# A change to a kernel

A Trainium2 kernel in raw Bass. Each change is traced through the code before it is run; then its result is given, and at the end why.

## The inputs

From the reference program:

~~~python
kernel_name = 'mk_prb_d1_jaxref_r8_c0c512'
~~~

The reference program's inputs, by name, type and shape:

~~~text
L0_attn_hidden_states: float32 [2, 512, 512]
L0_attn_qkv_w: float32 [12288, 512]
L0_attn_out_w: float32 [512, 4096]
L0_attn_gate_w: float32 [4096, 512]
L0_attn_norm_w: float32 [4096]
L0_ffn_W_base: float32 [512, 512]
L0_ffn_b_base: float32 [512]
L0_ffn_W_router: float32 [8, 512]
L0_ffn_A: float32 [8, 16, 512]
L0_ffn_B: float32 [8, 512, 16]
~~~

## The kernel

This version passes the check below. Parts that the changes do not touch are left out, as marked.

~~~python
from contextlib import ExitStack
import concourse.bass as bass
from concourse import mybir
F32 = mybir.dt.float32
F32R = mybir.dt.float32r
ALU = mybir.AluOpType
ACT = mybir.ActivationFunctionType
AX = mybir.AxisListType
P = 128
BATCH, SEQ, HID = 2, 512, 512
HEADS, D = 32, 128
KC = HID // P
TB = SEQ // P
# ... lines 14 to 16 left out
EXPERTS, RANK, TOP_K = 8, 16, 2
ER = EXPERTS * RANK
# ... lines 19 to 21 left out
SGS = HEADS // 4
STEPS = 8
UNITS = 8
V1, V2, QK1, QK2, G23, QK3, QK0, G01 = range(UNITS)
LAST = -UNITS
NEXT = UNITS
EV = {LAST + QK0: -1, V1: 0, V2: 1, QK1: 2, QK2: 3, QK3: 4, QK0: 5}
HEAD_OF = {LAST + QK0: 0, QK1: 1, QK2: 2, QK3: 3, QK0: 4}
# ... lines 30 to 33 left out
ROW = {"p": 0, "r": 0, "q": 1, "x": 1}
COL = {"p": 0, "r": 1, "q": 0, "x": 1}
BANK_AT = {(0, 0): "p", (0, 1): "r", (1, 0): "q", (1, 1): "x"}
# ... lines 37 to 42 stand in the diff
        return
# ... lines 44 to 49 stand in the diff
    return 32 * (5 * g + (k // 2 + 2))
def weights_in(g, i):
# ... lines 52 to 56 left out
def build(nc, x, w_chunks, norm_w, a_router, b_base, slopes, out):
    x_tok = x.rearrange("b (t p) c -> p (b t) c", p=P)
    out_tok = out.rearrange("b (t p) c -> p (b t) c", p=P)
    near_dram = nc.dram_tensor("near_dram", (HEADS, P, 2 * P), F32, kind="Internal").ap()
    keys_dram = nc.dram_tensor("keys_dram", (2, P, D // 32, 64), F32, kind="Internal").ap()
    hw_dram = nc.dram_tensor("hw_dram", (P, NTB * P), F32, kind="Internal").ap()
    ctx = ExitStack()
    with ctx:
        def sb(name, shape, dt=F32, at=ctx):
            return at.enter_context(nc.sbuf_tensor(name, shape, dt))
        def bank(name, n=1):
            return ctx.enter_context(nc.psum_tensor(name, [P, n, 512], F32))
        def sem(name):
            return ctx.enter_context(nc.semaphore(name))
# ... lines 71 to 83 left out
        xs = sb("xs", [P, SEQ])
        ys = sb("ys", [P, SEQ])
        tanh_g = sb("tanh_g", [P, 4, SEQ])
        sum_sq = sb("sum_sq", [P, BATCH, SEQ])
# ... lines 88 to 107 stand in the diff
            x_t = sb("x_t", [P, KC, BATCH, SEQ], at=before)
            diff = sb("diff", [P, 2 * P], at=before)
            ar = sb("ar", [P, KC, ER + EXPERTS], at=before)
            b12_hi = sb("b12_hi", [P, 2, SEQ], F32R, before)
            b12_lo = sb("b12_lo", [P, 2, SEQ], F32R, before)
            first_hi = sb("first_hi", [P, 2, 4, 256], F32R, before)
            first_lo = sb("first_lo", [P, 2, 4, 256], F32R, before)
            sb("between", [P, 480], at=before)
            h_keep = sb("h_keep", [P, NTB, ER + EXPERTS], at=before)
            rank, hot1, hot2, sm = (sb(f"sm{i}", [P, NTB, EXPERTS], at=before) for i in range(4))
            top1, top2, pick, gap = (sb(f"sm1_{i}", [P, NTB], at=before) for i in range(4))
# ... lines 119 to 125 stand in the diff
                for b in range(BATCH):
                    v_hi[r, b] = sb(f"v_hi{r}{b}", [P, 2, 256], F32R, within)
                    v_lo[r, b] = sb(f"v_lo{r}{b}", [P, 2, 256], F32R, within)
                    v_01[r, b] = sb(f"v_01{r}{b}", [P, 2, 256], at=within)
                    v_3[r, b] = sb(f"v_3{r}{b}", [P, 256], at=within)
            p_hi = sb("p_hi", [P, 2, HALF], F32R, within)
            p_lo = sb("p_lo", [P, 2, HALF], F32R, within)
            p_odd = sb("p_odd", [P, 2, P], at=within)
# ... lines 134 to 142 left out
            k_fade_now = sb("k_fade_now", [P, 2, 4], at=within)
# ... lines 144 to 158 left out
        side = bank("side")[:, 0, :]
# ... lines 160 to 165 left out
        x_in = [sem(f"x_in{t}") for t in range(NTB)]
        slope_in, norm_in, ar_in = sem("slope_in"), sem("norm_in"), sem("ar_in")
        raw_in = [sem(f"raw_in{i}") for i in range(2)]
        near_out, near_in, fade_in, hw_out, bias_in, stored = (
            sem(n) for n in ("near_out", "near_in", "fade_in", "hw_out", "bias_in", "stored"))
        y_in = [[sem(f"y_in{b}{u}") for u in range(2)] for b in range(BATCH)]
        bias_done = [[sem(f"bias_done{b}{u}") for u in range(2)] for b in range(BATCH)]
        consts, diff_made, near_made, ln = sem("consts"), sem("diff_made"), sem("near_made"), sem("ln")
        pow_ready, pow_done, xn_ready, turned = sem("pow_ready"), sem("pow_done"), sem("xn_ready"), sem("turned")
        xh_done, xl_done, xt_done = sem("xh_done"), sem("xl_done"), sem("xt_done")
        first_whi, first_qlo, first_wlo, first_ready = sem("first_whi"), sem("first_qlo"), sem("first_wlo"), sem("first_ready")
        first_silu, first_high, first_low, first_gate = sem("first_silu"), sem("first_high"), sem("first_low"), sem("first_gate")
        t1_made, t2_made, t3_made, t4_made = sem("t1_made"), sem("t2_made"), sem("t3_made"), sem("t4_made")
        t_hi_done, t_lo_done = sem("t_hi_done"), sem("t_lo_done")
        h_ready, h_kept, route, route_act, hw_done = sem("h_ready"), sem("h_kept"), sem("route"), sem("route_act"), sem("hw_done")
        hw_turned, hwt_done = sem("hw_turned"), sem("hwt_done")
        combos, wohi, wolo = sem("combos"), sem("wohi"), sem("wolo")
        whi = {j: sem(f"whi{j}") for j in range(1, 5)}
        wlo = {j: sem(f"wlo{j}") for j in range(1, 5)}
        m_done = {m: sem(f"m{m}_done") for m in range(1, 8)}
        m1_copied, u2_made, u2_copied, u3_copied = sem("m1_copied"), sem("u2_made"), sem("u2_copied"), sem("u3_copied")
        c22_made, c12_made = sem("c22_made"), sem("c12_made")
        silued = {c: sem(f"silued_{c}") for c in "pqrx"}
        high = {c: sem(f"high_{c}") for c in "pqrx"}
# ... lines 190 to 197 stand in the diff
        hwhi_done, hwlo_done, bthi_done, btlo_done = sem("hwhi_done"), sem("hwlo_done"), sem("bthi_done"), sem("btlo_done")
        rms_ready, result_done, scaled = sem("rms_ready"), sem("result_done"), sem("scaled")
        e_ready, e_added, part_done = sem("e_ready"), sem("e_added"), sem("part_done")
        root_done = [sem(f"root_done{b}") for b in range(BATCH)]
        last_out, last_done = sem("last_out"), sem("last_done")
# ... lines 203 to 213 left out
        def _(sp):
# ... lines 215 to 223 left out
            def load_near(head):
                at_least(sp, odd_masked, 2 * head)
                at_least(sp, masked, 2 * head)
                sp.dma_start(table[:], near_dram[bass.ds(head, 1)].rearrange("a p n -> (a p) n")).then_inc(near_in, 16)
            def load_fade(head):
# ... lines 229 to 242 stand in the diff
                sp.dma_start(acc[:, t, :], x_tok[:, t, :]).then_inc(x_in[t], 16)
            load_rows(0, 0, 3)
            for t in range(TB, NTB):
                sp.dma_start(acc[:, t, :], x_tok[:, t, :]).then_inc(x_in[t], 16)
# ... lines 247 to 262 left out
            def body(g, first=False, final=False):
# ... lines 264 to 268 left out
                move_keys(g, 1)
                load_near(4 * g + 1)
                unit_taken(g, QK1)
                load_rows(0, 20 * g + 8, 20 * g + 9)
# ... lines 273 to 279 stand in the diff
                    sp.dma_start(hw_dram, hw_t).then_inc(hw_out, 16)
                sp.wait_ge(wolo, 2 * g + 1)
                load_rows(0, 20 * g + 15, 20 * g + 16)
                unit_taken(g, G23)
                if final:
                    load_base(1, FFN_W[0], FFN_W[2])
                else:
# ... lines 287 to 297 stand in the diff
                load_rows(0, 20 * g + 18, 20 * g + 19)
                unit_taken(g, QK0)
                if final:
                    load_base(1, FFN_W[1], FFN_W[3])
                else:
# ... lines 303 to 310 stand in the diff
                    load_v(0, 0, 20 * g + 21, 20 * g + 31, 3)
# ... lines 312 to 314 left out
                    load_fade(4 * g + 4)
            body(0, first=True)
            with sp.Fori(1, SGS - 1) as g:
                body(g)
# ... lines 319 to 328 stand in the diff
                    if t >= 2:
                        for c in "pq":
                            sp.wait_ge(free[c], unit(SGS - 1, G01) + 1)
# ... lines 332 to 341 left out
        def _(pool):
# ... lines 343 to 347 left out
            pool.memset(ident[:], 0.0).then_inc(consts, 1)
# ... lines 349 to 380 left out
            def body(g, first=False, final=False):
# ... lines 382 to 412 left out
                def add_square(s):
                    if first and s < 0:
                        return
                    N = STEPS * g + s
# ... lines 417 to 550 left out
        def _(act):
            for t in (1, 3):
                act.dma_start(acc[:, t, :], x_tok[:, t, :]).then_inc(x_in[t], 16)
            act.preload_act_table_set("exp_and_others")
            def copy(out_, in_, **kw):
                return act.activation(out_, in_, ACT.Copy, **kw)
            def units(g):
                def copy_m1(i):
# ... lines 559 to 561 left out
                    copy(xs[:], bp).then_inc(m1_copied, 1)
                def copy_u2(i):
# ... lines 564 to 566 left out
                    copy(ys[:], bq).then_inc(u2_copied, 1)
                def copy_u3(i):
                    n = unit(g, i)
                    act.wait_ge(m_done[7], n + 1)
                    copy(xs[:], bq).then_inc(u3_copied, 1)
# ... lines 572 to 577 left out
                def before(i, b):
                    return STEPS * g + 2 * (HEAD_OF[i] - 1) + b + 1
                def silu(i, c):
                    b = COL[c]
                    made(i, c)
                    if i == V1:
                        at_least(act, att_ready, STEPS * (g - 1) + 4 * ROW[c] + 2 + b + 1)
                        to, of = v_01[ROW[c], b][:, :, :].rearrange("p t n -> p (t n)"), banks[c]
                    elif i == V2:
# ... lines 587 to 593 stand in the diff
                    act.activation(to, of, ACT.Silu).then_inc(silued[c], 1)
                def whole(i, c):
                    b = COL[c]
                    if i == V2:
                        made(i, c)
                        at_least(act, att_ready, STEPS * (g - 1) + 4 * ROW[c] + 2 + b + 1)
# ... lines 600 to 619 left out
                def gate(i, c):
# ... lines 621 to 623 left out
                    act.activation(tanh_g[:, 2 * ROW[c] + COL[c], :], banks[c], ACT.Tanh, scale=0.5).then_inc(free[c], 1)
# ... lines 625 to 635 left out
            def body(g, first=False, final=False):
                copy_m1_, copy_u2, copy_u3, silu_, whole_, hi_, gate_, weight = units(g)
                def copy_m1(i):
                    if first and i == V2:
                        act.wait_ge(route, 1)
                        act.activation(gap[:], gap[:], ACT.Tanh, scale=0.5).then_inc(route_act, 1)
# ... lines 642 to 654 left out
                def hw_high():
                    act.wait_ge(raw_in[0], raw_full(g, RAW_OF[QK3]) + 16)
                    act.wait_ge(att_ready, STEPS * g + 4)
                    copy(hw_hi[:], raw[0][:, :, :].rearrange("p a n -> p (a n)")).then_inc(hwhi_done, 1)
                def bt_high():
                    act.wait_ge(raw_in[0], raw_full(g, RAW_OF[QK3]) + 32)
                    act.wait_ge(att_ready, STEPS * g + 4)
                    copy(bt_hi[:], raw[0][:, 0:2, :].rearrange("p a n -> p (a n)")).then_inc(bthi_done, 1)
                def scale_part(t):
                    act.wait_ge(root_done[1], 1)
                    act.wait_ge(acc_done, 16 * g + TB + t + 1)
                    copy(acc[:, TB + t, :], acc[:, TB + t, :], scale=rs[:, 1, TB + t:TB + t + 1]).then_inc(scaled, 1)
                def out_weight(k):
                    act.wait_ge(raw_in[0], raw_full(g, RAW_WO[k]) + (32 if final and k == 1 else 0))
# ... lines 669 to 671 left out
                    copy(wo_hi[:, :, :].rearrange("p a n -> p (a n)"), raw[0][:, :, :].rearrange("p a n -> p (a n)")).then_inc(wohi, 1)
                def probs(s):
                    N = STEPS * g + s
                    act.wait_ge(odd_masked, N + 1)
                    act.wait_ge(masked, N + 1)
                    at_least(act, att_ready, N)
# ... lines 678 to 687 stand in the diff
                    at_least(act, cross_ready, N)
                    copy(state_hi[:], side[:, HALF:HALF + D]).then_inc(shi_done, 1)
                def squares(s):
                    if first and s < 0:
                        return
                    N = STEPS * g + s
                    act.wait_ge(att_whole, N + 1)
                    at_least(act, summed, N)
                    act.activation(square[:], att, ACT.Square).then_inc(squared, 1)
                def gated_hi(s):
                    if first and s < 0:
                        return
                    N = STEPS * g + s
                    act.wait_ge(gated_done, N + 1)
                    at_least(act, out_ready, 16 * g + G_FREE[s] if s >= 0 else 16 * g - 16 + G_FREE[s])
                    copy(g_hi[G_AT[s]][:], att, scale=norm_now[:, s // 2 % 4:s // 2 % 4 + 1]).then_inc(ghi_done, 1)
                if final:
                    weight(V2, 4)
                    gate(LAST + G01, "r")
# ... lines 707 to 714 stand in the diff
                    silu(V1, "x")
# ... lines 716 to 772 left out
                    weight(G23, 2)
# ... lines 774 to 780 stand in the diff
                    gated_hi(2)
                    silu(QK2, "x")
# ... lines 783 to 788 stand in the diff
                    weight(QK3, 3)
# ... lines 790 to 814 left out
                    copy_u3(QK3)
                    state_high(4)
                    weight(G01, 1)
# ... lines 818 to 825 stand in the diff
                    silu(QK3, "q")
# ... lines 827 to 836 left out
                    keys(6)
                    copy_u2(QK0)
                    gated_hi(5)
# ... lines 840 to 848 stand in the diff
                    squares(7)
                    copy_u2(G01)
                    copy_u3(G01)
# ... lines 852 to 858 left out
                gate(LAST + G01, "r")
# ... lines 860 to 867 stand in the diff
                silu(V1, "x")
# ... lines 869 to 925 left out
                weight(G23, 2)
# ... lines 927 to 933 stand in the diff
                gated_hi(2)
                silu(QK2, "x")
# ... lines 936 to 941 stand in the diff
                weight(QK3, 3)
# ... lines 943 to 965 left out
                copy_u3(QK3)
                state_high(4)
                weight(G01, 1)
# ... lines 969 to 976 stand in the diff
                silu(QK3, "q")
# ... lines 978 to 987 left out
                keys(6)
# ... lines 989 to 992 left out
                state_high(6)
# ... lines 994 to 1003 stand in the diff
                weight(NEXT + V1, 1)
# ... lines 1005 to 1023 left out
            copy_m1, copy_u2, copy_u3, silu, whole, hi, gate, weight = units(0)
            act.wait_ge(diff_made, 2)
            def nears(heads):
                for h in heads:
                    act.activation(near[h // 16][:, h % 16, :], diff[:], ACT.Exp, scale=SLOPES[h]).then_inc(near_made, 1)
            def turned_in(t):
                return turn[t % 4].rearrange("p (c n) -> p c n", c=KC)
            def tokens_hi(t):
                tok = slice(t % TB * P, t % TB * P + P)
                act.wait_ge(turned, t + 1)
                if t < TB:
                    copy(b_hi[:, 0:2, :, tok].rearrange("p a c n -> p (a c) n"), turned_in(t)).then_inc(xh_done, 1)
                else:
                    copy(b12_hi[:, :, tok], turned_in(t)[:, 0:2, :])
                    copy(b_hi[:, 2, :, tok], turned_in(t)[:, 2:4, :]).then_inc(xh_done, 1)
            def tokens_whole(t):
                act.wait_ge(xl_done, t + 1)
                copy(x_t[:, :, t // TB, t % TB * P:t % TB * P + P], turned_in(t)).then_inc(xt_done, 1)
# ... lines 1042 to 1127 left out
        def _(dve):
# ... lines 1129 to 1172 left out
            def body(g, first=False, final=False):
# ... lines 1174 to 1186 left out
                def take_fades():
                    if first:
                        dve.wait_ge(near_made, HEADS + 2)
# ... lines 1190 to 1204 stand in the diff
                    dve.wait_ge(near_in, 16 * (4 * g + s // 2) + 16)
                    at_least(dve, att_ready, N)
                    dve.tensor_tensor(p_odd[:], score[:, :, HALF:HALF + P], table[:, 0:P].unsqueeze(1).to_broadcast([P, 2, P]),
                                      ALU.mult).then_inc(odd_masked, 1)
                    dve.tensor_tensor(score[:, :, 0:HALF], score[:, :, 0:HALF], table[:].unsqueeze(1).to_broadcast([P, 2, HALF]),
                                      ALU.mult).then_inc(masked, 1)
                def probs_lo(s):
                    dve.wait_ge(phi_done, STEPS * g + s + 1)
                    dve.tensor_tensor(p_lo[:], score[:, :, 0:HALF], p_hi[:].bitcast(F32), ALU.subtract).then_inc(plo_done, 1)
                    if first and s == 0:
                        two_best()
                def state_low(s):
                    dve.wait_ge(shi_done, STEPS * g + s + 1)
                    dve.tensor_tensor(state_lo[:], side[:, HALF:HALF + D], state_hi[:].bitcast(F32), ALU.subtract).then_inc(slo_done, 1)
                def fade_cross(s):
# ... lines 1220 to 1225 stand in the diff
                    dve.wait_ge(att_ready, N + 1)
                    dve.wait_ge(cross_made, N + 1)
                    dve.tensor_tensor(att[:, HALF:], att[:, HALF:], cross[:], ALU.add).then_inc(att_whole, 1)
                def gate_att(s):
                    if first and s < 0:
                        return
                    dve.wait_ge(squared, STEPS * g + s + 1)
# ... lines 1233 to 1240 left out
                def gated_lo(s):
                    if first and s < 0:
                        return
                    dve.wait_ge(ghi_done, STEPS * g + s + 1)
# ... lines 1245 to 1338 left out
                if final:
# ... lines 1340 to 1370 left out
                    state_low(1)
# ... lines 1372 to 1378 stand in the diff
                    add_cross(1)
                    gate_att(1)
                    mask(2)
# ... lines 1382 to 1391 stand in the diff
                    gate_att(2)
# ... lines 1393 to 1396 left out
                    turn_keys(4)
# ... lines 1398 to 1427 left out
                    make_c12(QK3)
# ... lines 1429 to 1435 stand in the diff
                    fade_cross(5)
# ... lines 1437 to 1441 left out
                    turn_keys(7)
# ... lines 1443 to 1519 left out
                state_low(1)
# ... lines 1521 to 1527 stand in the diff
                add_cross(1)
                gate_att(1)
                mask(2)
# ... lines 1531 to 1540 stand in the diff
                gate_att(2)
# ... lines 1542 to 1545 left out
                turn_keys(4)
# ... lines 1547 to 1576 left out
                make_c12(QK3)
# ... lines 1578 to 1584 stand in the diff
                fade_cross(5)
# ... lines 1586 to 1590 left out
                turn_keys(7)
# ... lines 1592 to 1698 left out
        def _(pe):
# ... lines 1700 to 1706 left out
            def product(g, i, m, by_token=False, base=False):
# ... lines 1708 to 1723 left out
                if by_token:
                    for t in range(2):
                        tok = slice((2 * pair + t) * P, (2 * pair + t + 1) * P)
                        for kc in range(2):
                            mm = three(banks[b][:, t * 256:t * 256 + 256], hi[:, kc, tok], lo[:, kc, tok],
                                       w_hi[kc][:, wi, :], w_lo[kc][:, wi, :], fresh and t == 0 and kc == 0, kc == 1)
                else:
                    for kc in range(2):
                        w = slice(kc * P, kc * P + P)
                        mm = three(banks[b], w_hi[i % 2][:, wi, w], w_lo[i % 2][:, wi, w], hi[:, kc, :], lo[:, kc, :],
                                   fresh and kc == 0, kc == 1)
                mm.then_inc(m_done[m], 1)
            def body(g, first=False, final=False):
                def prod(i, *ms):
                    for m in ms:
                        if first and i == V1:
                            if m == 5:
                                pe.wait_ge(first_gate, 3)
                            if m == 7 or m == 4:
                                pe.wait_ge(t_lo_done, 3 if m == 7 else 4)
                        product(g, i, m, by_token=i in (V1, V2) or (final and i >= QK0), base=final and i >= QK0)
                def scores(s, with_state=False):
                    N = STEPS * g + s
                    b, n = s % 2, unit(g, UNIT_OF_HEAD[s // 2])
                    for c in ("p", "q") if b == 0 else ("r", "x"):
                        at_least(pe, free[c], n + 1)
                    if first and s == 0:
                        pe.wait_ge(h_kept, 3)
                    at_least(pe, plo_done, N)
                    for a in range(2):
                        pe.matmul(score[:, a, HALF:HALF + P], k_all[b][:, a * HALF + P:a * HALF + HALF], q_odd[b][:, a, :],
# ... lines 1755 to 1760 stand in the diff
                    mm.then_inc(scored, 1)
                def head_cols(s):
                    return slice(s // 2 % 2 * D, s // 2 % 2 * D + D)
                def state(s):
                    N, b, r = STEPS * g + s, s % 2, s // 4
                    pe.wait_ge(k_faded, N + 1)
                    at_least(pe, cross_made, N)
# ... lines 1768 to 1770 left out
                    for t in range(2):
                        mm = pe.matmul(side[:, HALF:HALF + D], keys_t[:, t, :], v_01[r, b][:, t, head_cols(s)], start=t == 0, stop=t == 1,
                                       skip_group_check=True)
                    mm.then_inc(state_made, 1)
                def inter(s):
                    N, b = STEPS * g + s, s % 2
                    pe.wait_ge(slo_done, N + 1)
                    three(side[:, 0:HALF], state_hi[:], state_lo[:], q_hi[b][:, HALF:], q_lo[b][:, HALF:], True, True).then_inc(cross_ready, 1)
                def attend(s):
                    N = STEPS * g + s
                    b, r = s % 2, s // 4
                    pe.wait_ge(odd_masked, N + 1)
                    pe.wait_ge(plo_done, N + 1)
# ... lines 1784 to 1794 left out
                    for a in range(2):
                        part(a, v_hi, p_lo)
                        mm = part(a, v_lo, p_hi, True)
                    mm.then_inc(att_ready, 1)
                def turn_hw(b):
                    pe.wait_ge(hw_done, b + 1)
                    at_least(pe, hwt_done, b)
                    for t in range(TB):
                        mm = pe.transpose(outp[:, t * P:t * P + P], h_keep[:, b * TB + t, 0:ER], ident[:])
                    mm.then_inc(hw_turned, 1)
                def output(*ts):
                    for t in ts:
                        if first and t < 0:
                            if t >= -2:
                                turn_hw(t + 2)
                            continue
                        if first and t == 0:
                            pe.wait_ge(hwt_done, 2)
                        pair, b = t // NTB % 2, t // TB % 2
                        pe.wait_ge(glo_done, STEPS * g + {(0, 0): 3, (0, 1): 4, (1, 0): 7, (1, 1): 0 if t < 0 else 8}[pair, b])
                        pe.wait_ge(wolo, 2 * g + pair + (1 if t >= 0 else -1))
                        last = t - 12 if final else -1
                        to = last_bank[last] if last >= 0 else outp
                        if last < 1:
                            at_least(pe, acc_done, 16 * g + t)
                        elif last == 1:
                            pe.wait_ge(glo_done, STEPS * SGS)
                        elif last == 2:
                            pe.wait_ge(e_added, 1)
                        else:
                            pe.wait_ge(e_added, 2)
                        tok = slice(t % TB * P, t % TB * P + P)
                        for cols in (slice(0, 256), slice(256, HID)) if last == TB - 1 else (slice(0, HID),):
                            if cols.start:
                                pe.wait_ge(free["q"], unit(g, G01) + 1)
                                to = bq
                            for h in range(2):
                                s = (2 * pair + h) * 2 + b
                                mm = three(to[:, cols], g_hi[G_AT[s]][:, tok], g_lo[G_AT[s]][:, tok], wo_hi[:, h, cols], wo_lo[:, h, cols],
                                           h == 0, h == 1)
                            mm.then_inc(out_ready if last < 0 else last_out, 1)
                def more_experts(u):
# ... lines 1837 to 1839 left out
                    for t in range(2):
                        mm = expert(score[:, u, t * 256:t * 256 + 256], TB + 2 * u + t, 1, t == 0)
                    mm.then_inc(e_ready, 1)
                def rms(b, n):
                    pe.wait_ge(summed, STEPS * SGS - 1 + b)
                    pe.wait_ge(cross_made, STEPS * SGS)
                    if n == 1:
                        pe.wait_ge(pow_ready, 4)
                    for t in range(TB):
                        mm = pe.matmul(side[:, TB * b + t:TB * b + t + 1], sum_sq[:, b, t * P:t * P + P], ones[:],
                                       start=True, stop=True, skip_group_check=True)
                    mm.then_inc(rms_ready, 1)
                if final:
# ... lines 1853 to 1881 left out
                    scores(3)
# ... lines 1883 to 1890 stand in the diff
                    attend(3)
                    prod(G23, 7)
                    output(2)
                    prod(G23, 5)
                    output(3)
# ... lines 1896 to 1914 left out
                    output(7)
# ... lines 1916 to 1920 left out
                    prod(QK0, 4)
# ... lines 1922 to 1930 stand in the diff
                    attend(7)
                    more_experts(1)
                    output(10)
# ... lines 1934 to 1936 left out
                    output(11)
# ... lines 1938 to 1973 left out
                scores(3)
# ... lines 1975 to 1982 stand in the diff
                attend(3)
                prod(G23, 7)
                output(2)
                prod(G23, 5)
                output(3)
# ... lines 1988 to 2006 left out
                output(7)
# ... lines 2008 to 2011 left out
                attend(6)
# ... lines 2013 to 2021 stand in the diff
                attend(7)
                output(10)
                prod(G01, 5, 7)
                output(11)
                prod(G01, 4, 2, 3)
            def turn_tokens(t):
# ... lines 2028 to 2030 left out
                for c in range(KC):
                    mm = pe.transpose(turn[t % 4][:, c * P:(c + 1) * P], acc[:, t, c * P:(c + 1) * P], ident[:])
                mm.then_inc(turned, 1)
            def router(t):
                pe.wait_ge(xt_done, max(t, TB + t // 3) + 1)
                at = t % 3 * (ER + EXPERTS)
                for kc in range(KC):
                    mm = pe.matmul(routed[t // 3][:, at:at + ER + EXPERTS], x_t[:, kc, t // TB, t % TB * P:t % TB * P + P], ar[:, kc, :],
                                   start=t % 3 == 0 and kc == 0, stop=kc == KC - 1, skip_group_check=True)
                mm.then_inc(h_ready, 1)
            def first_rows(r, b):
# ... lines 2042 to 2045 left out
                for kc in range(KC):
                    w = slice(kc % 2 * P, kc % 2 * P + P)
                    at = 2 * (r % 2) + kc // 2
# ... lines 2049 to 2054 left out
                    mm = three(first_bank[r], first_hi[:, r // 2, at, w], first_lo[:, r // 2, at, w], hi, lo, kc == 0, kc == KC - 1)
                mm.then_inc(first_ready, 1)
            def first_head():
                def q(half, w_, b_, first, last):
                    tok = slice(256 * half, 256 * half + 256)
                    for kc in range(KC):
                        w = slice(kc % 2 * P, kc % 2 * P + P)
                        mm = pe.matmul(bp[:, tok], w_[:, 0, kc // 2, w], b_[:, kc // 2, kc % 2, tok], start=first and half == 0 and kc == 0,
                                       stop=last and kc == KC - 1, skip_group_check=True)
                    return mm
                def k(w_, b_, first, last):
                    for kc in range(KC):
                        w = slice(kc % 2 * P, kc % 2 * P + P)
                        mm = pe.matmul(bq, w_[:, 0, 2 + kc // 2, w], b_[:, kc // 2, kc % 2, :], start=first and kc == 0,
# ... lines 2069 to 2077 left out
                for half in range(2):
                    pe.wait_ge(xl_done, 2 * half + 2)
                    mm = q(half, first_hi, b_lo, False, half == 1)
# ... lines 2081 to 2146 left out
~~~

## The check

Each version is built for the chip and then run in the instruction-level simulator with its race detector on. The run must end, and the outputs must be finite and agree with the reference within bounds. A version can fail by a data race, a semaphore race, a deadlock, NaN or inf, wrong values, a read of memory that it has not written, or a refusal by the build. The simulator fills memory that was never written with NaN and refuses most reads of bytes that still belong to an earlier tile.

## Change 1, to the kernel above

~~~diff
--- before.py
+++ after.py
@@ -37,6 +37,8 @@
 HALF = 2 * P
 G_AT = (0, 1, 2, 0, 2, 1, 0, 2)
 G_FREE = (-4, 0, 0, 4, 4, 8, 8, 12)
+MOVED = (0, 1, 3, 4, 5, 7)
+TURNED = (2, 6)
 SLOPES = tuple(2.0 ** (-8.0 / HEADS * (h + 1)) * (1.0 - 1 / (32 - 1 + 1e-5) + 1e-5) for h in range(HEADS))
 def at_least(eng, sem, value):
     if isinstance(value, int) and value <= 0:
@@ -44,6 +46,8 @@
     eng.wait_ge(sem, value)
 def unit(g, i):
     return UNITS * g + i
+def turned_by_pe(g, s):
+    return len(TURNED) * g + TURNED.index(s)
 def ev(g, i):
     return 6 * g + EV[i]
 def raw_full(g, k):
@@ -88,20 +92,20 @@
         square = sb("square", [P, SEQ])
         table = sb("table", [P, HALF])
         fade = sb("fade", [P, HALF])
-        k_blocks = sb("k_blocks", [P, HALF])
         keys_t = sb("keys_t", [P, 2, D])
         state_hi = sb("state_hi", [P, D], F32R)
         state_lo = sb("state_lo", [P, D], F32R)
-        cross = sb("cross", [P, HALF])
+        cross = k_blocks = sb("cross", [P, HALF])
+        ident = sb("ident", [P, P])
         q_hi, q_lo, k_hi, k_lo, q_odd, k_all, y = ([None] * BATCH for _ in range(7))
         for b in range(BATCH):
             with ExitStack() as within:
-                q_hi[b] = sb(f"q_hi{b}", [P, SEQ], F32R, within)
-                q_lo[b] = sb(f"q_lo{b}", [P, SEQ], F32R, within)
                 k_hi[b] = sb(f"k_hi{b}", [P, 2, P], F32R, within)
                 k_lo[b] = sb(f"k_lo{b}", [P, 2, P], F32R, within)
                 q_odd[b] = sb(f"q_odd{b}", [P, 2, P], at=within)
                 k_all[b] = sb(f"k_all{b}", [P, SEQ], at=within)
+                q_hi[b] = sb(f"q_hi{b}", [P, SEQ], F32R, within)
+                q_lo[b] = sb(f"q_lo{b}", [P, SEQ], F32R, within)
             y[b] = sb(f"y{b}", [P, TB, HID])
             sb(f"past_y{b}", [P, 2 * P])
         with ExitStack() as before:
@@ -119,7 +123,6 @@
             stats = sb("stats", [P, NTB, 6], at=before)
             mean_var = sb("mean_var", [P, NTB, 2], at=before)
             norm = sb("norm", [P, HEADS], at=before)
-            ident = sb("ident", [P, P], at=before)
         with ExitStack() as within:
             v_hi, v_lo, v_01, v_3 = ({} for _ in range(4))
             for r in range(2):
@@ -190,8 +193,9 @@
         free = {c: sem(f"free_{c}") for c in "pqrx"}
         scored, odd_masked, masked, phi_done, plo_done = (
             sem(n) for n in ("scored", "odd_masked", "masked", "phi_done", "plo_done"))
-        k_turned, keys_out, keys_in, k_faded, fades_now, state_made, shi_done, slo_done = (
-            sem(n) for n in ("k_turned", "keys_out", "keys_in", "k_faded", "fades_now", "state_made", "shi_done", "slo_done"))
+        k_turned, blocks_turned, k_faded, fades_now, state_made, shi_done, slo_done = (
+            sem(n) for n in ("k_turned", "blocks_turned", "k_faded", "fades_now", "state_made", "shi_done", "slo_done"))
+        keys_out, keys_in = ({s: sem(f"{n}{s}") for s in MOVED} for n in ("keys_out", "keys_in"))
         cross_ready, cross_made, att_whole = sem("cross_ready"), sem("cross_made"), sem("att_whole")
         att_ready, squared, summed, gated_done = sem("att_ready"), sem("squared"), sem("summed"), sem("gated_done")
         ghi_done, glo_done, out_ready, acc_done = sem("ghi_done"), sem("glo_done"), sem("out_ready"), sem("acc_done")
@@ -229,14 +233,20 @@
                 at_least(sp, cross_made, 2 * head)
                 sp.dma_start(fade[:], near_dram[bass.ds(head, 1), 0:1].rearrange("a p n -> (a p) n").to_broadcast([P, HALF])).then_inc(fade_in, 16)
             def move_keys(g, s):
-                sp.wait_ge(k_turned, STEPS * g + s + 1)
+                sp.wait_ge(blocks_turned, STEPS * g + s + 1)
                 for i in range(D // 32):
-                    sp.dma_start(keys_dram[s % 2, :, i, :].rearrange("(j t) n -> t j n", j=4),
-                                 k_blocks[32 * i:32 * i + 32, :].rearrange("t (j n) -> t j n", j=4)).then_inc(keys_out, 16)
-                sp.wait_ge(keys_out, 64 * (STEPS * g + s + 1))
+                    sp.dma_start(keys_dram[MOVED.index(s) % 2, :, i, :].rearrange("(j t) n -> t j n", j=4),
+                                 k_blocks[32 * i:32 * i + 32, :].rearrange("t (j n) -> t j n", j=4)).then_inc(keys_out[s], 16)
+                sp.wait_ge(keys_out[s], 64 * g + 64)
                 at_least(sp, state_made, STEPS * g + s)
                 for a in range(2):
-                    sp.dma_start(keys_t[:, a, :].rearrange("p (i c) -> p i c", c=32), keys_dram[s % 2, :, :, 32 * a:32 * a + 32]).then_inc(keys_in, 16)
+                    sp.dma_start(keys_t[:, a, :].rearrange("p (i c) -> p i c", c=32), keys_dram[MOVED.index(s) % 2, :, :, 32 * a:32 * a + 32]).then_inc(keys_in[s], 16)
+            def load_y(u, b):
+                sp.wait_ge(scored if u == 0 else cross_ready, STEPS * SGS - 1 + b)
+                if b == 1:
+                    sp.wait_ge(blocks_turned, STEPS * SGS)
+                for t in (2 * u, 2 * u + 1):
+                    sp.dma_start(y[b][:, t, :], x_tok[:, b * TB + t, :]).then_inc(y_in[b][u], 16)
             def unit_taken(g, i):
                 sp.wait_ge(wlo[3], unit(g, i) + 1)
             for t in (0, 2):
@@ -273,7 +283,6 @@
                 load_fade(4 * g + 1)
                 unit_taken(g, QK2)
                 load_rows(1, 20 * g + 13, 20 * g + 17)
-                move_keys(g, 2)
                 move_keys(g, 3)
                 if first:
                     sp.wait_ge(hwt_done, 2)
@@ -287,11 +296,13 @@
                     load_rows(1, 20 * g + 20, 20 * g + 22)
                 load_near(4 * g + 2)
                 move_keys(g, 4)
-                load_fade(4 * g + 2)
+                if not final:
+                    load_fade(4 * g + 2)
                 unit_taken(g, QK3)
                 if final:
                     sp.wait_ge(hw_out, 16)
                     sp.dma_start(raw[0][:, :, :].rearrange("p a n -> p (a n)"), hw_dram).then_inc(raw_in[0], 16)
+                    load_fade(4 * g + 2)
                     sp.wait_ge(hwlo_done, 1)
                     sp.dma_start(raw[0][:, 0:2, :], w_chunks[FFN_B:FFN_B + 1].rearrange("a p (c n) -> (a p) c n", c=2)).then_inc(raw_in[0], 16)
                     sp.wait_ge(btlo_done, 1)
@@ -303,8 +314,9 @@
                     load_rows(1, 20 * g + 23, 20 * g + 27)
                 move_keys(g, 5)
                 load_near(4 * g + 3)
-                move_keys(g, 6)
                 load_fade(4 * g + 3)
+                if final:
+                    load_y(0, 0)
                 move_keys(g, 7)
                 if not final:
                     sp.wait_ge(wolo, 2 * g + 2)
@@ -319,10 +331,9 @@
             body(SGS - 1, final=True)
             sp.wait_ge(att_ready, STEPS * (SGS - 1) + 4)
             sp.dma_start(base_b[:], b_base.rearrange("(a h) -> a h", a=1).to_broadcast([P, HID])).then_inc(bias_in, 16)
-            for b in range(BATCH):
-                sp.wait_ge(cross_ready, STEPS * SGS - 1 + b)
-                for t in range(TB):
-                    sp.dma_start(y[b][:, t, :], x_tok[:, b * TB + t, :]).then_inc(y_in[b][t // 2], 16)
+            load_y(0, 1)
+            load_y(1, 0)
+            load_y(1, 1)
             for t in (0, 1, 2, 3, 4, 5, 6, 7):
                 if t < TB:
                     sp.wait_ge(result_done, t + 1)
@@ -587,7 +598,9 @@
                         to = of = banks[c][:, 0:256]
                     elif ROW[c] == 1:
                         at_least(act, scored, before(i, b))
-                        at_least(act, k_turned, before(i, b))
+                        s = 2 * (HEAD_OF[i] - 1) + b
+                        if s in MOVED:
+                            act.wait_ge(blocks_turned, STEPS * g + s + 1)
                         to, of = k_all[b][:], banks[c]
                     else:
                         to = of = banks[c]
@@ -678,10 +691,16 @@
                     copy(p_hi[:], score[:, :, 0:HALF]).then_inc(phi_done, 1)
                 def keys(s):
                     N, h = STEPS * g + s, s // 2
-                    act.wait_ge(keys_in, 32 * (N + 1))
                     act.wait_ge(fades_now, g + 1)
-                    copy(keys_t[:, 0, :], keys_t[:, 0, :], scale=k_fade_now[:, 0, h:h + 1])
-                    copy(keys_t[:, 1, :], keys_t[:, 1, :], scale=k_fade_now[:, 1, h:h + 1]).then_inc(k_faded, 1)
+                    if s in MOVED:
+                        act.wait_ge(keys_in[s], 32 * g + 32)
+                        of = keys_t
+                    else:
+                        act.wait_ge(k_turned, turned_by_pe(g, s) + 1)
+                        at_least(act, state_made, N)
+                        of = side[:, 0:HALF].rearrange("p (t d) -> p t d", t=2)
+                    copy(keys_t[:, 0, :], of[:, 0, :], scale=k_fade_now[:, 0, h:h + 1])
+                    copy(keys_t[:, 1, :], of[:, 1, :], scale=k_fade_now[:, 1, h:h + 1]).then_inc(k_faded, 1)
                 def state_high(s):
                     N = STEPS * g + s
                     act.wait_ge(state_made, N + 1)
@@ -707,8 +726,8 @@
                     copy_m1(V1)
                     copy_u2(V1)
                     probs(0)
+                    copy_u3(V1)
                     keys(0)
-                    copy_u3(V1)
                     silu(V1, "p")
                     hi(V1, "p")
                     silu(V1, "q")
@@ -774,7 +793,6 @@
                     copy_u3(QK2)
                     whole(QK2, "p")
                     weight(G23, 4)
-                    keys(3)
                     squares(2)
                     hi(QK2, "p")
                     silu(QK2, "q")
@@ -783,6 +801,7 @@
                     hi(QK2, "q")
                     hi(QK2, "x")
                     probs(3)
+                    keys(3)
                     weight(QK3, 1)
                     copy_m1(G23)
                     state_high(3)
@@ -818,8 +837,8 @@
                     weight(G01, 2)
                     hi(QK3, "p")
                     probs(5)
+                    keys(5)
                     squares(4)
-                    keys(5)
                     silu(QK3, "x")
                     hi(QK3, "x")
                     gated_hi(4)
@@ -840,9 +859,9 @@
                     out_weight(1)
                     state_high(6)
                     copy_u3(QK0)
-                    keys(7)
                     squares(6)
                     gated_hi(6)
+                    keys(7)
                     probs(7)
                     state_high(7)
                     copy_m1(G01)
@@ -860,8 +879,8 @@
                 copy_m1(V1)
                 copy_u2(V1)
                 probs(0)
+                copy_u3(V1)
                 keys(0)
-                copy_u3(V1)
                 silu(V1, "p")
                 hi(V1, "p")
                 silu(V1, "q")
@@ -927,7 +946,6 @@
                 copy_u3(QK2)
                 whole(QK2, "p")
                 weight(G23, 4)
-                keys(3)
                 squares(2)
                 hi(QK2, "p")
                 silu(QK2, "q")
@@ -936,6 +954,7 @@
                 hi(QK2, "q")
                 hi(QK2, "x")
                 probs(3)
+                keys(3)
                 weight(QK3, 1)
                 copy_m1(G23)
                 state_high(3)
@@ -969,8 +988,8 @@
                 weight(G01, 2)
                 hi(QK3, "p")
                 probs(5)
+                keys(5)
                 squares(4)
-                keys(5)
                 silu(QK3, "x")
                 hi(QK3, "x")
                 gated_hi(4)
@@ -994,10 +1013,10 @@
                 whole(QK0, "p")
                 copy_u3(QK0)
                 hi(QK0, "p")
-                keys(7)
                 squares(6)
                 silu(QK0, "q")
                 gated_hi(6)
+                keys(7)
                 hi(QK0, "q")
                 probs(7)
                 silu(QK0, "x")
@@ -1190,15 +1209,19 @@
                     at_least(dve, k_faded, STEPS * g)
                     dve.tensor_copy(k_fade_now[:], k_fade[:, :, bass.ds(4 * g, 4)]).then_inc(fades_now, 1)
                 def turn_keys(s):
-                    N, b = STEPS * g + s, s % 2
+                    b = s % 2
                     if first and s < 2:
                         dve.wait_ge(first_silu, {0: 2, 1: 4}[b])
                     else:
                         u = UNIT_OF_HEAD[s // 2]
                         dve.wait_ge(silued["qx"[b]], ev(g, u) + 1)
-                    at_least(dve, keys_out, 64 * N)
+                    last = MOVED[MOVED.index(s) - 1]
+                    if s:
+                        dve.wait_ge(keys_out[last], 64 * g + 64)
+                    else:
+                        at_least(dve, keys_out[last], 64 * g)
                     dve.transpose(k_blocks[:, :].rearrange("p (j a c) -> p j a c", a=2, c=32),
-                                  k_all[b][:, 0:HALF].rearrange("p (a j c) -> p j a c", a=2, c=32)).then_inc(k_turned, 1)
+                                  k_all[b][:, 0:HALF].rearrange("p (a j c) -> p j a c", a=2, c=32)).then_inc(blocks_turned, 2 if s - 1 in TURNED else 1)
                 def mask(s):
                     N = STEPS * g + s
                     dve.wait_ge(scored, N + 1)
@@ -1220,6 +1243,7 @@
                     N = STEPS * g + s
                     dve.wait_ge(cross_ready, N + 1)
                     dve.wait_ge(fade_in, 16 * (4 * g + s // 2) + 16)
+                    dve.wait_ge(keys_out[(1, 1, 3, 4, 5, 5, 7, 7)[s]], 64 * g + 64)
                     dve.tensor_tensor(cross[:], side[:, 0:HALF], fade[:], ALU.mult).then_inc(cross_made, 1)
                 def add_cross(s):
                     N = STEPS * g + s
@@ -1372,7 +1396,6 @@
                     make_c22(QK1)
                     lo(QK1, "p")
                     lo(QK1, "q")
-                    turn_keys(2)
                     make_c12(QK1)
                     lo(QK1, "x")
                     fade_cross(1)
@@ -1382,10 +1405,10 @@
                     lo(QK1, "r")
                     make_u2(QK2)
                     probs_lo(2)
+                    turn_keys(3)
                     add_out(-1)
                     gated_lo(1)
                     state_low(2)
-                    turn_keys(3)
                     make_c22(QK2)
                     fade_cross(2)
                     add_cross(2)
@@ -1429,7 +1452,6 @@
                     gated_lo(4)
                     lo(QK3, "x")
                     lo(QK3, "q")
-                    turn_keys(6)
                     state_low(5)
                     add_out(6)
                     lo(QK3, "r")
@@ -1521,7 +1543,6 @@
                 make_c22(QK1)
                 lo(QK1, "p")
                 lo(QK1, "q")
-                turn_keys(2)
                 make_c12(QK1)
                 lo(QK1, "x")
                 fade_cross(1)
@@ -1531,10 +1552,10 @@
                 lo(QK1, "r")
                 make_u2(QK2)
                 probs_lo(2)
+                turn_keys(3)
                 add_out(-1)
                 gated_lo(1)
                 state_low(2)
-                turn_keys(3)
                 make_c22(QK2)
                 fade_cross(2)
                 add_cross(2)
@@ -1578,7 +1599,6 @@
                 gated_lo(4)
                 lo(QK3, "x")
                 lo(QK3, "q")
-                turn_keys(6)
                 state_low(5)
                 add_out(6)
                 lo(QK3, "r")
@@ -1755,6 +1775,11 @@
                                   start=True, stop=False, skip_group_check=True)
                     if with_state:
                         state(s)
+                    if s in TURNED:
+                        at_least(pe, cross_made, N)
+                        for t in range(2):
+                            mm = pe.transpose(side[:, t * P:t * P + P], k_all[b][:, t * P:t * P + P], ident[:])
+                        mm.then_inc(k_turned, 1)
                     for a in range(2):
                         mm = three(score[:, a, 0:HALF], k_hi[b][:, a, :], k_lo[b][:, a, :], q_hi[b][:, a * HALF:a * HALF + HALF],
                                    q_lo[b][:, a * HALF:a * HALF + HALF], False, True)
@@ -1883,8 +1908,8 @@
                     prod(QK2, 3)
                     prod(G23, 1)
                     state(3)
+                    prod(G23, 6)
                     output(0)
-                    prod(G23, 6)
                     prod(G23, 2)
                     output(1)
                     inter(3)
@@ -1922,9 +1947,10 @@
                     scores(7)
                     prod(QK0, 3)
                     state(7)
+                    prod(G01, 1)
                     output(8)
                     inter(7)
-                    prod(G01, 1, 6)
+                    prod(G01, 6)
                     more_experts(0)
                     rms(0, 0)
                     output(9)
@@ -1975,8 +2001,8 @@
                 prod(QK2, 3)
                 prod(G23, 1)
                 state(3)
+                prod(G23, 6)
                 output(0)
-                prod(G23, 6)
                 prod(G23, 2)
                 output(1)
                 inter(3)
@@ -2013,9 +2039,9 @@
                 prod(QK0, 4)
                 scores(7)
                 prod(QK0, 3)
-                output(8)
                 state(7)
                 prod(G01, 1)
+                output(8)
                 inter(7)
                 prod(G01, 6)
                 output(9)
~~~

### Trace

**Step 1. The hunks, in order.**
- Constants MOVED and TURNED; `turned_by_pe` gives 2g + index.
- `cross = k_blocks` share 1 KiB; `ident` becomes permanent; q_hi and q_lo move behind k_all in the storage that y[b] later takes.
- New semaphore blocks_turned; keys_out and keys_in become six each.
- SP: `move_keys` for six steps only, DRAM slot by MOVED index; `load_y`; final `load_fade(4g+2)` later; move_keys(2) and (6) removed; y loads split.
- ACT: silu waits on blocks_turned; `keys` reads `side` for s = 2, 6; keys(0), (3), (5), (7) moved later; copy_u3(V1) ahead of keys(0).
- DVE: `turn_keys` waits and increment; `fade_cross` waits on keys_out; turn_keys(2), (6) removed; turn_keys(3) moved.
- PE: transposes in scores(2), (6); prod(G23,6) ahead of output(0); output(8) later.

**Step 2. Counts of blocks_turned.** Increments at s = 0, 1, 3, 4, 5, 7 are 1, 1, 2, 1, 1, 2, from `2 if s - 1 in TURNED else 1`. At g=0 the values are 1, 2, 4, 5, 6, 8; at g=3 they are 25, 26, 28, 29, 30, 32; at g=7 the last is 64. `move_keys` asks 8g+s+1: 1, 2, 4, 5, 6, 8. The silu waits ask the same values, and `STEPS * SGS` = 64 is reached. The counts agree.

**Step 3. keys_out and keys_in.** Four DMAs of 16 give 64 per group on keys_out[s], two give 32 on keys_in[s]. Every wait asks a full total, 64g+64 or 32g+32, which the Trainium skill's DMA page demands before data counts as landed. turn_keys(0) asks keys_out[7] >= 64g, the previous group's total, skipped at g=0. No partial completion can satisfy these waits.

**Step 4. DRAM slots.** MOVED indices give slots 0,1,0,1,0,1, an even number per group. Does move 3 overwrite slot 0 while move 0's read runs? Move 1 already waited state_made >= 8g+1; state(0) waits k_faded, after keys(0) waited keys_in[0]. Move 7 reuses slot 1 of move 4; move 5 waited for state(4). Move 0 of the next group reuses slot 0 of move 5; move 7 waited state_made >= 8g+7. Each reuse is ordered.

**Step 5. keys_t.** For s=2, ACT writes it after `at_least(act, state_made, N)`, N = 8g+2, so state(1) has read it. The DMA of move 3 waits 8g+3, so state(2) has consumed ACT's values. s=6 and 7 repeat this with 8g+6 and 8g+7.

**Step 6. The new PSUM use.** The transposes write `side[:, t*P:t*P+P]`, two disjoint 128-column ranges, fp32 in and fp32 out, 1 KiB. Might DVE or ACT still read that bank? `at_least(pe, cross_made, N)` with N=2 requires fade_cross(1); that follows inter(1), which waited slo_done, itself behind state_high(1). All earlier readers are finished. After k_turned, PE's next side write is state(2), which waits k_faded, hence after ACT's reads. state's `start=t == 0` resets its own group; no group in side remains open across the transpose, because inter has ended. No collision remains.

**Step 7. Values.** Transposing k_all columns tP to tP+P gives token by feature, so side[:, t*128+d] equals keys_t[:, t, d]. The old path puts token a*128+j*32+c at partition 32j+c, index a, feature 32i+n. These match, and k_fade_now[:, t, h] scales both. k_turned totals 2g+1 for s=2 and 2g+2 for s=6, as `turned_by_pe` asks.

**Step 8. k_all reuse.** silu(QK2,"q") overwrites k_all[0] after `scored` >= 8g+3; the transposes precede the matmul that increments scored on PE, whose matmuls complete in order. Odd steps wait blocks_turned: QK2 "x" asks 8g+4. The DVE now issues turn_keys(3) after probs_lo(2), before add_cross(2); ACT reaches that silu after squares(2). No cycle appears there.

**Step 9. cross over k_blocks.** turn_keys(3) comes after add_cross(1), a VectorE instruction earlier on a strict FIFO; the flush between VectorE ops orders that read before the overwrite. fade_cross(2) waits keys_out[3], so the four DMAs have read the blocks. turn_keys(4) follows add_cross(2). fade_cross(0) and (1) require keys_out[1]; turn_keys(1)'s place is not printed. turn_keys(5) against add_cross(3), and turn_keys(7) against add_cross(5), are also in left-out lines.

**Step 10. New waits and cycles.** fade_cross(2) needs move 3, behind unit_taken(QK2); move 2 sat there before and state(2) no longer needs SP. fade_cross(4) needs keys_out[5], behind unit_taken(QK0), and in the final body behind hwlo_done and btlo_done. Could those need fade_cross(4)? hw_high and bt_high ask only raw_in and att_ready 8g+4, given by attend(3). The GpSimd halves and weight(QK0,3) lie in left-out lines.

**Step 11. scores(2) and keys(2).** The transposes need inter(1) earlier on PE, and ACT must not sit in keys(2) before state_high(1). Those lines are left out. `with_state` at s=2 would also be circular, but no printed call passes it there. For s=6, keys(6) follows squares(4) and probs(5) in the print; state_high(5)'s place is left out.

**Step 12. keys(3) and keys(7).** probs(3) needs attend(2); PE prints attend(3) after state(3), and attend(2) is not in the later print, so it belongs earlier. gated_hi(6) asks out_ready 16g+8, satisfied by output(7), before state(7). silu(QK0,"q") needs QK0 products, and prod(QK0,4) and (3) precede state(7). output(8) now follows state(7), so it cannot hold back keys(7). keys(0) behind copy_u3(V1) needs prod(V1,7) before state(0), which is not printed.

**Step 13. y storage.** k_hi 1, k_lo 1, q_odd 1, k_all 2, q_hi 2, q_lo 2 KiB total 9; y is 8 plus 1 of past_y. load_y(0,b) writes bytes 0 to 4095: k_hi, k_lo, q_odd and k_all[0:256]. For b=0, scored >= 63 ends scores(6), transposes included. For b=1, scored 64 and blocks_turned 64 end scores(7) and turn_keys(7). load_y(1,b) takes the rest of k_all, q_hi and half of q_lo after inter, cross_ready 63+b. Each y_in reaches 32 as before.

**Step 14. ident, space, SP order.** ident was last in `before`, so nothing else in that block shifts relatively; permanent storage shrinks by 512 bytes net. Named semaphores rise to 144, of the 256 on the core, of which some are reserved.

**Step 15. Weighing.** No printed line yields a fault. A hang through unseen order is the leading residue, then a clobber of cross. The riskiest new access is the transpose into side, closed by `at_least(pe, cross_made, N)` and the later k_faded wait. The forecast is a pass.

Verdict before the run: it passes the check (chance of passing: 70 in 100).

### Result

The version passed the check. It also gave the right result on a Trainium2 chip.

## Why change 1 passed

A near version read memory that it had not written, or went out of bounds:

~~~text
RuntimeError: Attempt to read data for sbuf tensor ident (id: 70) accessed memory that's potentially conflicting with
  - wo_lo (line 70, 
~~~

From that version to this one:

~~~diff
--- before.py
+++ after.py
@@ -93,9 +93,9 @@
         table = sb("table", [P, HALF])
         fade = sb("fade", [P, HALF])
-        k_blocks = sb("k_blocks", [P, HALF])
         keys_t = sb("keys_t", [P, 2, D])
         state_hi = sb("state_hi", [P, D], F32R)
         state_lo = sb("state_lo", [P, D], F32R)
-        cross = sb("cross", [P, HALF])
+        cross = k_blocks = sb("cross", [P, HALF])
+        ident = sb("ident", [P, P])
         q_hi, q_lo, k_hi, k_lo, q_odd, k_all, y = ([None] * BATCH for _ in range(7))
         for b in range(BATCH):
@@ -124,5 +124,4 @@
             mean_var = sb("mean_var", [P, NTB, 2], at=before)
             norm = sb("norm", [P, HEADS], at=before)
-            ident = sb("ident", [P, P], at=before)
         with ExitStack() as within:
             v_hi, v_lo, v_01, v_3 = ({} for _ in range(4))
@@ -1245,4 +1244,5 @@
                     dve.wait_ge(cross_ready, N + 1)
                     dve.wait_ge(fade_in, 16 * (4 * g + s // 2) + 16)
+                    dve.wait_ge(keys_out[(1, 1, 3, 4, 5, 5, 7, 7)[s]], 64 * g + 64)
                     dve.tensor_tensor(cross[:], side[:, 0:HALF], fade[:], ALU.mult).then_inc(cross_made, 1)
                 def add_cross(s):
~~~

The easiest break was the identity operand of the new transposes `pe.transpose(side[:, t * P:t * P + P], k_all[b][:, t * P:t * P + P], ident[:])`, which run at steps 2 and 6 of every group. The line that keeps it right is `ident = sb("ident", [P, P])`, held by the outer `ctx` rather than by `before`.

In the near version it was `ident = sb("ident", [P, P], at=before)`. That stack closes and later tensors take its bytes; the message names the read of `ident` and the overlapping `wo_lo`. The reader is likely one of these transposes; the message does not name it. `wo_lo`'s allocation is not printed.

In the kernel before the change, the printed ident reads are the setup token turns and `turn_hw`, called only under `first and t < 0`; no printed read comes after the first group.

The rule comes from the check and the message: a tensor written only in setup and read in every group may not lie in storage that others write before those reads.

The permanent identity costs 512 bytes per partition, and `cross = k_blocks` gives back 1024. That sharing needs `dve.wait_ge(keys_out[(1, 1, 3, 4, 5, 5, 7, 7)[s]], 64 * g + 64)`, so the four DMAs have read the blocks before `cross[:]` is written. Sharing without that wait: not run.

The trace in hindsight. The forecast was right. Steps 6 to 9 carried it, but step 14 treated `ident` only as space, never as a tensor whose old bytes were reused.

Step 1 is false: "keys(0), (3), (5), (7) moved later"; `keys(5)` moved earlier, ahead of `squares(4)`.

Step 9 is false: "the flush between VectorE ops orders that read before the overwrite". The VectorE page says an instruction that is not held starts earlier. The order comes from `att_whole`, awaited by `squares(1)`, then `squared`, awaited by `gate_att(1)` ahead of `turn_keys(3)`.

Steps 9 to 12 left places in unprinted lines open; the simulator pass settles them for that run, and the chip gave the right result.

To carry over. When a setup tensor gains a reader inside the main loop, check which stack allocated it and whether later tensors take its bytes before that read. When two buffers are merged to make room, check that each write waits for the other's last reader.
